# A change to a kernel

A Trainium2 kernel in Tile for eight cores. Each change is traced through the code before it is run; then its result is given, and at the end why.

## The inputs

From the reference program:

~~~python
kernel_name = 'mk_cond_resid_d1_seqx_r2_324d77'
_drawn_inputs = setup_float32
def setup_float32(seed: int=0):
    np.random.seed(seed)
    _w = jnp.asarray
    def _rec_inputs():
        import jax
        import jax.numpy as jnp
        _rk = jax.random.key(0)
        x = 7.22e-05 + 1 * jax.random.normal(jax.random.fold_in(_rk, 1), (16, 512, 1024), jnp.float32)
        _lenS = 512 - jax.random.randint(jax.random.fold_in(_rk, 7), (16,), 0, max(1, 512 // 4) + 1, jnp.int32)
        _lenS2 = 512 - jax.random.randint(jax.random.fold_in(_rk, 8), (16,), 0, max(1, 512 // 4) + 1, jnp.int32)
        cond_2048 = jax.random.bernoulli(jax.random.fold_in(_rk, 11), 0.5063, (16, 1024)).astype(jnp.float32)
        return (x, cond_2048)
    x, cond_2048 = _rec_inputs()
    def _L0_cond_setup():
        import jax, jax.numpy as jnp
        import numpy as np
        NH = 8
        NEG = -1e+30
        key = jax.random.key(0)
        k1, k2, k3, k4 = jax.random.split(key, 4)
        B, D, T = (4, 512, 1024)
        x = jax.random.normal(k1, (B, D, T), dtype=jnp.float32)
        mask = jax.random.randint(k2, (B, T), 0, 2).astype(jnp.float32)
        lim = float(np.sqrt(6.0 / (D + D)))
        Wq = jax.random.uniform(k3, (D, D), dtype=jnp.float32, minval=-lim, maxval=lim)
        Wo = jax.random.uniform(k4, (D, D), dtype=jnp.float32, minval=-lim, maxval=lim)
        return {'x': x, 'mask': mask, 'Wq': Wq, 'Wo': Wo}
    _L0_cond_all = _L0_cond_setup()
    _L0_cond_in = {k: v for k, v in _L0_cond_all.items() if k in ('Wq', 'Wo')}
    del _L0_cond_all
    return {'x': x, 'cond_2048': cond_2048, 'L0_cond_Wq': _L0_cond_in['Wq'], 'L0_cond_Wo': _L0_cond_in['Wo']}
def setup_float32(seed=0):
    import zlib
    import numpy as np
    out = dict(_drawn_inputs(seed))
    spreads = {}
    factors = {}
    for name, (base, spread) in spreads.items():
        noise = np.random.default_rng([zlib.crc32(name.encode()), seed]).standard_normal(out[name].shape)
        drawn = base * np.exp(spread * noise) if base else spread * noise
        out[name] = jnp.asarray(drawn.astype(out[name].dtype))
    for name, factor in factors.items():
        out[name] = (out[name] * factor).astype(out[name].dtype)
    return out
def setup_inputs():
    return {k: jnp.asarray(v).astype(jnp.bfloat16) for k, v in setup_float32(0).items()}
~~~

## The kernel

This version passes the check below.

~~~python
import numpy as np
from concourse import mybir
from concourse.libnrt import get_dma_mask_from_physical, logical_to_physical_core_id
BF = mybir.dt.bfloat16
F16 = mybir.dt.float16
F32 = mybir.dt.float32
I32 = mybir.dt.int32
U16 = mybir.dt.uint16
U32 = mybir.dt.uint32
AF = mybir.ActivationFunctionType
ALU = mybir.AluOpType
AX = mybir.AxisListType
ET = mybir.EngineType
NB = 2
H = 8
DK = 64
D = 512
T = 1024
NS = 576
UCOL = 0
SCALE = 0.125
NEG = -1e30
NRC = NB * 3 * 4
TINY = 1e-30
QC = [[(0, 224), (224, 224), (448, 128)], [(0, 224), (224, 192), (416, 160)]]
TC = [[(0, 368), (368, 400), (768, 256)], [(0, 368), (368, 352), (720, 304)]]
TG = [[372, 402, 258], [372, 354, 306]]
GROUPS = ((1, 2), (4, 6), (5, 3, 7))
FINE = ((1,), (2,), (4,), (6,), (5,), (3,), (7,))
NSW = 128
def input_shard_spec():
    return {
        "x": (("core_a", "core_b", "hbm"), None, None),
        "cond_2048": (("core_a", "core_b", "hbm"), None),
    }
def _consts():
    p = np.arange(128)
    cols = {}
    parts = []
    at = 0
    def put(name, a):
        nonlocal at
        a = np.asarray(a, dtype=np.float32)
        cols[name] = (at, at + a.shape[1])
        parts.append(a)
        at += a.shape[1]
    put("ident", np.eye(128))
    put("upper", (p[:, None] < p[None, :]))
    put("half", np.stack([np.broadcast_to(((p % 16) // 8 == h)[None, :], (128, 128)) for h in range(2)], 1).reshape(128, 256))
    put("sel", np.stack([(p[:, None] == 2 * np.arange(64)[None, :] + h) for h in range(2)], 1).reshape(128, 128))
    put("iota16", np.broadcast_to(np.arange(16)[None], (128, 16)))
    put("iotac", np.broadcast_to(np.arange(36)[None], (128, 36)))
    put("tval", p[:, None] * 8 + np.arange(8)[None])
    lim = np.zeros((128, NB, 8))
    for b in range(NB):
        for c, (t0, tw) in enumerate(TC[b]):
            t = p[:, None] * 8 + np.arange(8)[None]
            lim[:, b][(t >= t0) & (t < t0 + tw)] = QC[b][c][0] + QC[b][c][1]
    put("limit", lim.reshape(128, NB * 8))
    put("slot", np.stack([p, 128 + p, 256 + p, 384 + p, 512 + p % 64], 1))
    return np.concatenate(parts, 1).astype(np.float16), cols
def dense(tc, nc, m_in, xs, wqT, woT, ident, early, slots, open_link, groups, link, links, out):
    HT = T // 2
    land = [slots(early[pr], 0, 2 * HT) for pr in range(2)]
    def view(core, b, half, pr):
        return out[core * NB + b].rearrange("(a p) t -> p a t", p=128)[:, 2 * pr:2 * pr + 2, half * HT:(half + 1) * HT]
    def send(b, half, y):
        open_link(f"d{b}{half}", (0, 1), land=land)
        cc = link[0]
        for pr in range(2):
            sems = link[1][pr]
            for arm in tc.SwitchCoreId([ET.Pool, ET.SP], n=NSW):
                me = arm.logical % 8
                root = logical_to_physical_core_id(arm.logical - me, arm.node_id_4)
                if me == 0:
                    cc.wait_entry_barrier(synchronizes=[])
                    nc.gpsimd.dma_start(out=view(0, b, half, pr), in_=y[pr][:])
                    for i, g in enumerate(groups(pr)):
                        tot = sum(bin(get_dma_mask_from_physical(logical_to_physical_core_id(arm.logical + r, arm.node_id_4), root)).count("1") for r in g)
                        cc.wait_inc(sems[i], tot, acquire=[land[pr][:, r - 1] for r in g])
                        for r in g:
                            nc.gpsimd.dma_start(out=view(r, b, half, pr), in_=land[pr][:, r - 1].rearrange("p (a t) -> p a t", a=2))
                else:
                    mask = get_dma_mask_from_physical(int(arm) % 128, root)
                    cc.remote_dma(land[pr][:, me - 1], y[pr][:].rearrange("p a t -> p (a t)"), remote_sem=sems[[me in g for g in groups(pr)].index(True)], pid=root % 8, routing_id=arm.pa.rid, dma_engine_mask=mask)
    with tc.sbuf_pool(name="dense", bufs=1) as dp, tc.sbuf_pool(name="dense2", bufs=2) as d2, tc.psum_pool(name="dps", bufs=2) as ps:
        ones = dp.tile([1, 128], BF, name="d_ones")
        nc.vector.memset(ones[:], 1.0)
        for b in range(NB):
            mrow = dp.tile([1, T], BF, name="d_mrow")
            mcol = dp.tile([128, 8], BF, name="d_mcol")
            nc.gpsimd.dma_start(out=mrow[:], in_=m_in[b:b + 1, :])
            nc.gpsimd.dma_start(out=mcol[:], in_=m_in[b].rearrange("(a p) -> p a", p=128))
            rmask = dp.tile([128, 8], F32, name="d_rmask")
            nc.vector.tensor_copy(out=rmask[:], in_=mcol[:])
            cm = dp.tile([128, T], F32, name="d_cm")
            for i in range(2):
                mp = ps.tile([128, 512], F32, name="d_mp", tag="a")
                nc.tensor.matmul(mp[:], lhsT=ones[:], rhs=mrow[:, 512 * i:512 * i + 512], start=True, stop=True)
                nc.vector.tensor_copy(out=cm[:, 512 * i:512 * i + 512], in_=mp[:])
            bias = dp.tile([128, T], F32, name="d_bias")
            nc.vector.tensor_scalar(out=bias[:], in0=cm[:], scalar1=1.0, scalar2=-NEG, op0=ALU.subtract, op1=ALU.mult)
            qd = dp.tile([128, 4, T], BF, name="d_q")
            vd = dp.tile([128, 8, D], BF, name="d_v")
            for hp in range(4):
                for i in range(2):
                    qp = ps.tile([128, 512], F32, name="d_qp", tag="a")
                    for dt in range(4):
                        nc.tensor.matmul(qp[:], lhsT=wqT[:, dt, 128 * hp:128 * hp + 128], rhs=xs[b][:, dt, 512 * i:512 * i + 512], start=dt == 0, stop=dt == 3)
                    nc.vector.tensor_copy(out=qd[:, hp, 512 * i:512 * i + 512], in_=qp[:])
            for tt in range(8):
                vp = ps.tile([128, 512], F32, name="d_vp", tag="a")
                for dt in range(4):
                    nc.tensor.matmul(vp[:], lhsT=xs[b][:, dt, 128 * tt:128 * tt + 128], rhs=wqT[:, dt], start=dt == 0, stop=dt == 3)
                nc.vector.tensor_copy(out=vd[:, tt], in_=vp[:])
            for qt in range(8):
                if qt % 4 == 0:
                    y = [d2.tile([128, 2, HT], BF, name=f"d_y{pr}") for pr in range(2)]
                ctx = d2.tile([128, D], BF, name="d_ctx")
                for h in range(H):
                    r = slice(64 * (h % 2), 64 * (h % 2) + 64)
                    sp = ps.tile([128, 2, 512], F32, name="d_s", tag="s")
                    for i in range(2):
                        nc.tensor.matmul(sp[:, i], lhsT=qd[r, h // 2, 128 * qt:128 * qt + 128], rhs=qd[r, h // 2, 512 * i:512 * i + 512], start=True, stop=True)
                    L = d2.tile([128, T], F32, name="d_L")
                    nc.vector.scalar_tensor_tensor(out=L[:], in0=sp[:].rearrange("p a k -> p (a k)"), scalar=0.125, in1=cm[:], op0=ALU.mult, op1=ALU.mult)
                    nc.vector.tensor_tensor(out=L[:], in0=L[:], in1=bias[:], op=ALU.add)
                    nc.vector.tensor_scalar(out=L[:], in0=L[:], scalar1=rmask[:, qt:qt + 1], scalar2=None, op0=ALU.mult)
                    mx = d2.tile([128, 3], F32, name="d_mx")
                    nc.vector.reduce_max(out=mx[:, 0:1], in_=L[:], axis=AX.X)
                    nc.vector.tensor_scalar_mul(out=mx[:, 1:2], in0=mx[:, 0:1], scalar1=-1.0)
                    P = d2.tile([128, T], BF, name="d_P")
                    nc.scalar.activation(out=P[:], in_=L[:], func=AF.Exp, bias=mx[:, 1:2], accum_out=mx[:, 2:3])
                    tp = ps.tile([128, 8, 128], BF, name="d_tp", tag="t")
                    for kt in range(8):
                        nc.tensor.transpose(tp[:, kt], P[:, 128 * kt:128 * kt + 128], ident[:])
                    PT = d2.tile([128, 8, 128], BF, name="d_PT")
                    nc.scalar.copy(out=PT[:], in_=tp[:])
                    cx = ps.tile([128, 512], F32, name="d_cx", tag="a")
                    for kt in range(8):
                        nc.tensor.matmul(cx[:, 0:64], lhsT=PT[:, kt], rhs=vd[:, kt, 64 * h:64 * h + 64], start=kt == 0, stop=kt == 7)
                    rs = d2.tile([128, 1], F32, name="d_rs")
                    nc.vector.reciprocal(rs[:], mx[:, 2:3])
                    nc.vector.tensor_scalar(out=ctx[:, 64 * h:64 * h + 64], in0=cx[:, 0:64], scalar1=rs[:], scalar2=None, op0=ALU.mult)
                tp = ps.tile([128, 8, 128], BF, name="d_tp", tag="t")
                for hp in range(4):
                    nc.tensor.transpose(tp[:, hp], ctx[:, 128 * hp:128 * hp + 128], ident[:])
                cT = d2.tile([128, 4, 128], BF, name="d_cT")
                nc.scalar.copy(out=cT[:], in_=tp[:, 0:4])
                for mt in range(4):
                    op = ps.tile([128, 512], F32, name="d_op", tag="a")
                    for hp in range(4):
                        nc.tensor.matmul(op[:, 0:128], lhsT=woT[:, hp, 128 * mt:128 * mt + 128], rhs=cT[:, hp], start=hp == 0, stop=hp == 3)
                    nc.vector.tensor_tensor(out=y[mt // 2][:, mt % 2, 128 * (qt % 4):128 * (qt % 4) + 128], in0=op[:, 0:128], in1=xs[b][:, mt, 128 * qt:128 * qt + 128], op=ALU.add)
                if qt % 4 == 3:
                    send(b, qt // 4, y)
        links.close()
def kernel(tc, ins, outs):
    nc = tc.nc
    out = outs[0]
    x_in, m_in, wq_in, wo_in = ins["x"], ins["cond_2048"], ins["L0_cond_Wq"], ins["L0_cond_Wo"]
    carr, cc_cols = _consts()
    ctab = nc.inline_tensor(carr)
    from contextlib import ExitStack
    es = ExitStack()
    with es:
        recvp = es.enter_context(tc.sbuf_pool(name="recv", bufs=1))
        cp = es.enter_context(tc.sbuf_pool(name="const", bufs=1))
        fast = es.enter_context(ExitStack())
        wp = fast.enter_context(tc.sbuf_pool(name="work", bufs=1))
        xp = fast.enter_context(tc.sbuf_pool(name="xi", bufs=5))
        bp = fast.enter_context(tc.sbuf_pool(name="batch", bufs=2))
        pp = fast.enter_context(tc.sbuf_pool(name="probs", bufs=4))
        ps_s = fast.enter_context(tc.psum_pool(name="ps_s", bufs=2))
        ps_v = fast.enter_context(tc.psum_pool(name="ps_v", bufs=2))
        ps_m = fast.enter_context(tc.psum_pool(name="ps_m", bufs=2))
        NCH = NB * 6
        w0, w1, w2 = (2 * t for _, t in TC[0])
        early = [recvp.tile([128, 7 * (w0 + w1)], BF, name=f"early{pr}") for pr in range(2)]
        late = [recvp.tile([128, 7 * w2], BF, name=f"late{pr}") for pr in range(2)]
        next0 = [recvp.tile([128, 7 * 2 * TC[1][0][1]], BF, name=f"next{pr}") for pr in range(2)]
        def slots(tile, at, w):
            return tile[:, 7 * at:7 * (at + w)].rearrange("p (r w) -> p r w", r=7)
        recv = [slots(early[pr], 0, w0) for pr in range(2)] + [slots(early[pr], w0, w1) for pr in range(2)] + [slots(late[pr], 0, w2) for pr in range(2)]
        recv += [slots(next0[pr], 0, 2 * TC[1][0][1]) for pr in range(2)]
        n1, n2 = (2 * TC[1][c][1] for c in (1, 2))
        recv += [slots(early[pr], 0, n1) for pr in range(2)] + [slots(early[pr], n1, n2) for pr in range(2)]
        mk = cp.tile([128, NB, 8], BF, name="mk")
        ct = cp.tile([128, carr.shape[1]], F16, name="ct")
        xs = [cp.tile([128, 4, T], BF, name=f"x{b}") for b in range(NB)]
        wq = xp.tile([128, 4, D], BF, name="wq", tag="xi")
        wo = xp.tile([128, 4, D], BF, name="wo", tag="xi")
        with tc.manual_schedule(engines={ET.SP}):
            nc.sync.dma_start(out=mk[:], in_=m_in.rearrange("b (p j) -> p b j", j=8))
            nc.sync.dma_start(out=ct[:], in_=ctab[:, :])
            for pr in range(2):
                nc.sync.dma_start(out=xs[0][:, 2 * pr:2 * pr + 2], in_=x_in[0, 256 * pr:256 * (pr + 1), :].rearrange("(a p) t -> p a t", p=128))
                nc.sync.dma_start(out=wq[:, :, 256 * pr:256 * pr + 256], in_=wq_in.rearrange("(a p) i -> p a i", p=128)[:, :, 256 * pr:256 * pr + 256])
            for pr in range(2):
                nc.sync.dma_start(out=xs[1][:, 2 * pr:2 * pr + 2], in_=x_in[1, 256 * pr:256 * (pr + 1), :].rearrange("(a p) t -> p a t", p=128))
            nc.sync.dma_start(out=wo[:], in_=wo_in.rearrange("(a p) i -> p a i", p=128))
        def cst(name, lo=0, hi=None):
            a, b = cc_cols[name]
            return ct[:, a + lo:(b if hi is None else a + hi)]
        junk = cp.tile([128, 128], BF, name="junk")
        nc.vector.memset(junk[:].bitcast(U32), 0)
        one8 = cp.tile([128, 8], F32, name="one8")
        nc.vector.memset(one8[:], 1.0)
        onem = cp.tile([128, 128], F16, name="onem")
        nc.vector.memset(onem[:], 1.0)
        ident = cp.tile([128, 128], BF, name="ident")
        fold = cp.tile([128, 64], BF, name="fold")
        wqT = cp.tile([128, 4, D], BF, name="wqT")
        woT = cp.tile([128, 4, D], BF, name="woT")
        V = [wp.tile([128, 5, 4, 130], BF, name=f"V{b}") for b in range(NB)]
        qT = [wp.tile([128, 4, NS], BF, name=f"qT{b}") for b in range(NB)]
        oc = [wp.tile([128, 2, NS + 1, 2], BF, name=f"oc{b}") for b in range(NB)]
        def clear_pads(b):
            nc.gpsimd.memset(V[b][:, 4].rearrange("p a b -> p (a b)").bitcast(U32), 0)
        def warm(n):
            for _ in range(n):
                wt = ps_v.tile([128, 512], F32, name="wt", tag="pv")
                nc.tensor.matmul(wt[:], lhsT=junk[:, 0:128], rhs=junk[:].unsqueeze(1).to_broadcast([128, 4, 128]), start=True, stop=True)
        rcs = cp.tile([128, NRC, 2, 2], F32, name="rcs")
        nc.gpsimd.memset(rcs[:], 1.0)
        goods = cp.tile([128, NRC * 4 + 2 * NB * 8], F16, name="goods")
        cs = cp.tile([128, NB, 8], F16, name="cs")
        rowtot = cp.tile([128, NB], F16, name="rowtot")
        offs = cp.tile([128, 2, NB], F32, name="offs")
        vi = cp.tile([128, NB, 8], I32, name="vi")
        ab = cp.tile([128, 2, NB, 8], I32, name="ab")
        abf = cp.tile([128, 2, NB, 8], F16, name="abf")
        tm = cp.tile([128, NB, 8], F16, name="tm")
        gidx = [cp.tile([128, 36], U16, name=f"gidx{b}") for b in range(NB)]
        uidx = [[cp.tile([128, -(-TG[b][c] // 16)], U16, name=f"uidx{b}_{c}") for c in range(3)] for b in range(NB)]
        valid = cp.tile([128, NB, 5], F32, name="valid")
        vm = cp.tile([128, NB, 8], F16, name="vm")
        def number_slots():
            for b in range(NB):
                nc.vector.tensor_tensor_scan(out=cs[:, b], data0=one8[:], data1=mk[:, b], initial=0.0, op0=ALU.mult, op1=ALU.add)
            nc.vector.tensor_copy(out=rowtot[:], in_=cs[:, :, 7])
            off = ps_m.tile([128, 2, NB], F32, name="off", tag="m")
            nc.tensor.matmul(off[:, 0], lhsT=cst("upper"), rhs=rowtot[:], start=True, stop=True)
            nc.tensor.matmul(off[:, 1], lhsT=onem[:], rhs=rowtot[:], start=True, stop=True)
            nc.vector.tensor_tensor(out=tm[:], in0=mk[:], in1=cst("tval").unsqueeze(1).to_broadcast([128, NB, 8]), op=ALU.mult)
            nc.vector.tensor_copy(out=ident[:], in_=cst("ident"))
            nc.vector.tensor_tensor(out=fold[:], in0=ident[:, 0:64], in1=ident[:, 64:128], op=ALU.add)
            nc.vector.tensor_copy(out=offs[:], in_=off[:])
            nc.vector.scalar_tensor_tensor(out=vi[:], in0=cs[:], scalar=-1.0, in1=offs[:, 0].unsqueeze(2).to_broadcast([128, NB, 8]), op0=ALU.add, op1=ALU.add)
            nc.vector.tensor_scalar(out=ab[:, 0], in0=vi[:], scalar1=4, scalar2=None, op0=ALU.arith_shift_right)
            nc.vector.tensor_scalar(out=ab[:, 1], in0=vi[:], scalar1=15, scalar2=None, op0=ALU.bitwise_and)
            nc.vector.tensor_copy(out=abf[:], in_=ab[:])
        bmr = [cp.tile([128, 8, 8, 16], F16, name=f"bmr{b}") for b in range(NB)]
        am = [cp.tile([128, 8, 36], F16, name=f"am{b}") for b in range(NB)]
        um = [cp.tile([128, 2, 128], F16, name=f"um{b}") for b in range(NB)]
        def gather_digits(b):
            bm = cp.tile([128, 8, 16], F16, name=f"bm{b}")
            nc.vector.tensor_tensor(out=bm[:], in0=cst("iota16").unsqueeze(1).to_broadcast([128, 8, 16]), in1=abf[:, 1, b].unsqueeze(2).to_broadcast([128, 8, 16]), op=ALU.is_equal)
            nc.vector.tensor_tensor(out=am[b][:], in0=cst("iotac").unsqueeze(1).to_broadcast([128, 8, 36]), in1=abf[:, 0, b].unsqueeze(2).to_broadcast([128, 8, 36]), op=ALU.is_equal)
            nc.vector.tensor_tensor(out=bm[:], in0=bm[:], in1=tm[:, b].unsqueeze(2).to_broadcast([128, 8, 16]), op=ALU.mult)
            nc.vector.tensor_copy(out=bmr[b][:], in_=bm[:].unsqueeze(2).to_broadcast([128, 8, 8, 16]))
        def gather_index_sum(b, gp):
            for j in range(8):
                nc.tensor.matmul(gp, lhsT=bmr[b][:, j].rearrange("p a c -> p (a c)"), rhs=am[b][:, j], start=j == 0, stop=j == 7)
        def output_digits(b):
            nc.vector.scalar_tensor_tensor(out=vm[:, b], in0=vi[:, b], scalar=1.0, in1=mk[:, b], op0=ALU.add, op1=ALU.mult)
            for h in range(2):
                nc.vector.tensor_tensor(out=um[b][:, h].rearrange("p (a j) -> p a j", j=8), in0=vm[:, b].unsqueeze(1).to_broadcast([128, 16, 8]), in1=cst("half", 128 * h, 128 * h + 128).rearrange("p (a j) -> p a j", j=8), op=ALU.mult)
        def gather_index_store(b, gp):
            nc.vector.tensor_scalar(out=gidx[b][:], in0=gp, scalar1=float(T - 1), scalar2=0.0, op0=ALU.min, op1=ALU.max)
        def output_index_sum(b, up):
            for h in range(2):
                nc.tensor.matmul(up, lhsT=um[b][:, h], rhs=cst("sel", 64 * h, 64 * h + 64), start=h == 0, stop=h == 1)
        def output_index_store(b, up):
            for c in range(3):
                w = uidx[b][c].shape[1]
                lo = TC[b][c][0] // 16
                top = float(QC[b][c][0] + QC[b][c][1])
                m = min(w, 64 - lo)
                if m < w:
                    nc.vector.memset(uidx[b][c][:], 0)
                nc.vector.tensor_scalar(out=uidx[b][c][:, 0:m], in0=up[:, lo:lo + m], scalar1=top, scalar2=0.0, op0=ALU.min, op1=ALU.max)
        def transpose_weight(src, dst, its, acts):
            for it in its:
                tp = ps_m.tile([128, D], BF, name="tp", tag="m")
                for ot in range(4):
                    nc.tensor.transpose(tp[:, 128 * ot:128 * (ot + 1)], src[:, ot, 128 * it:128 * (it + 1)], ident[:])
                if it in acts:
                    nc.scalar.copy(out=dst[:, it], in_=tp[:])
                else:
                    nc.vector.tensor_copy(out=dst[:, it], in_=tp[:])
        xc = [None] * NB
        xsum = cp.tile([128, NB, 4], F32, name="xsum")
        mean = cp.tile([128, NB, 4], BF, name="mean")
        uni1 = cp.tile([128, 4], BF, name="uni1")
        xi = {}
        def interleave(b, dt, act):
            pr, e = dt // 2, dt % 2
            if e == 0:
                xi[b, pr] = xp.tile([128, T, 2], BF, name="xi", tag="xi")
            if act:
                nc.scalar.activation(out=xi[b, pr][:, :, e], in_=xs[b][:, dt], func=AF.Copy, accum_out=xsum[:, b, dt:dt + 1])
            else:
                nc.vector.tensor_scalar(out=xi[b, pr][:, :, e], in0=xs[b][:, dt], scalar1=1.0, scalar2=None, op0=ALU.mult, op1=ALU.add, accum_out=xsum[:, b, dt:dt + 1])
        def gather_x_slot(b):
            xc[b] = bp.tile([128, 2, NS, 2], BF, name="xc")
        def gather_x(b, pr):
            nc.gpsimd.indirect_copy(
                out=xc[b][:, pr, 0:NS, :].bitcast(U32).rearrange("p a b -> p (a b)"),
                data=xi[b, pr][:].bitcast(U32).rearrange("p a b -> p (a b)"),
                idxs=gidx[b][:, 0:36], i_know_this_is_slow=True)
        def mark_valid(b):
            nc.vector.tensor_scalar(out=valid[:, b], in0=cst("slot"), scalar1=offs[:, 1, b:b + 1], scalar2=None, op0=ALU.is_lt)
        def valid_columns(b):
            nc.gpsimd.tensor_copy(out=V[b][:, 0:4, :, 0:130:129], in_=valid[:, b, 0:4].unsqueeze(2).unsqueeze(3).to_broadcast([128, 4, 4, 2]))
            for e in range(2):
                r = slice(64 * e, 64 * e + 64)
                nc.gpsimd.tensor_copy(out=V[b][r, 4, :, 129 * e:129 * e + 1], in_=valid[r, b, 4:5].unsqueeze(1).to_broadcast([64, 4, 1]))
        def vproj(b, vp, st, dts):
            if st == 4:
                for dt in dts:
                    for e in range(2):
                        c = slice(64 * e, 64 * e + 64)
                        nc.tensor.matmul(vp[c].rearrange("p (h d) -> p h d", h=4)[:, :, c], lhsT=xc[b][:, dt // 2, 512:576, dt % 2], rhs=wqT[:, dt].rearrange("p (h d) -> p h d", h=4)[:, :, c], start=dt == 0, stop=dt == 3)
                return
            for dt in dts:
                nc.tensor.matmul(vp, lhsT=xc[b][:, dt // 2, 128 * st:128 * (st + 1), dt % 2], rhs=wqT[:, dt], start=dt == 0, stop=dt == 3)
        def vstore(b, vp, st, act):
            v3 = vp.rearrange("p (h d) -> p h d", h=4)
            vld = valid[:, b, st:st + 1]
            if st < 4:
                if act:
                    nc.scalar.activation(out=V[b][:, st, :, 1:129], in_=v3, func=AF.Copy, scale=vld)
                else:
                    nc.vector.tensor_scalar(out=V[b][:, st, :, 1:129], in0=v3, scalar1=vld, scalar2=None, op0=ALU.mult)
            else:
                for e in range(2):
                    r = slice(64 * e, 64 * e + 64)
                    if act:
                        nc.scalar.activation(out=V[b][r, st, :, 1 + 64 * e:65 + 64 * e], in_=v3[r, :, 64 * e:64 * e + 64], func=AF.Copy, scale=vld[r])
                    else:
                        nc.vector.tensor_scalar(out=V[b][r, st, :, 1 + 64 * e:65 + 64 * e], in0=v3[r, :, 64 * e:64 * e + 64], scalar1=vld[r], scalar2=None, op0=ALU.mult)
        def transpose_q(b, hp, act, pool=None):
            pool, w, tag = pool or (ps_m, 320, "m")
            tf = pool.tile([128, w], F32, name="tq", tag=tag)
            tp = tf[:, 0:256].bitcast(BF)
            for st in range(4):
                nc.tensor.transpose(tp[:, 128 * st:128 * (st + 1)], V[b][:, st, hp, 1:129], ident[:])
            nc.tensor.matmul(tf[:, 256:320], lhsT=V[b][:, 4, hp, 1:129], rhs=fold[:], start=True, stop=True)
            if act and hp == 1:
                nc.scalar.copy(out=qT[b][:, hp, 0:512], in_=tp)
                nc.scalar.copy(out=qT[b][:, hp, 512:576], in_=tf[:, 256:320])
            else:
                nc.vector.tensor_copy(out=qT[b][:, hp, 0:512], in_=tp)
                nc.vector.tensor_copy(out=qT[b][:, hp, 512:576], in_=tf[:, 256:320])
        def uniform_sum(qm):
            for mt in range(4):
                for dt in range(4):
                    nc.tensor.matmul(qm[:, NB * mt:NB * mt + NB], lhsT=wqT[:, dt, 128 * mt:128 * (mt + 1)], rhs=mean[:, :, dt], start=dt == 0, stop=dt == 3)
        def uniform_rows(s, row):
            s.ctxT = bp.tile([128, 4, s.qn + 1], BF, name="ctxTu", tag="ctxT")
            nc.vector.tensor_copy(out=s.ctxT[:, :, UCOL], in_=row)
        VALUES = -2
        class Chunk:
            def __init__(s, b, c):
                s.b, s.c = b, c
                s.q0, s.qn = QC[b][c]
                s.nt = -(-s.qn // 128)
                s.at = [ti * (s.qn - 128) for ti in range(s.nt)]
                s.kpt = 4 if s.qn <= 128 else 2
                s.u = 1 if c == 0 else 0
                s.P = {}
                s.g = {}
                s.y = {}
                s.ctxT = None
            def units(s):
                u = [(s, hp, k0) for hp in range(4) for k0 in range(0, 4, s.kpt)]
                u.insert(2 if s.c == 0 else 0, (s, -1, 0))
                return u
        def fill(u):
            s, hp, k0 = u
            b, q0, qn = s.b, s.q0, s.qn
            if hp == VALUES:
                vt = ps_s.tile([128, 2, 512], F32, name="s", tag="s")
                n = 2 if k0 < 4 else 1
                for i in range(n):
                    vproj(1, vt[:, i], k0 + i, range(4))
                for i in range(n):
                    vstore(1, vt[:, i], k0 + i, True)
                return
            sp = ps_s.tile([128, 2, 512], F32, name="s", tag="s")
            if hp < 0:
                for h, e in ((0, 0), (2, 1), (1, 0), (3, 1), (2, 0), (0, 1), (3, 0), (1, 1)):
                    r = slice(64 * e, 64 * e + 64)
                    nc.tensor.matmul(sp[r, h // 2, (h % 2) * qn:(h % 2 + 1) * qn], lhsT=qT[b][r, h, 512:576], rhs=qT[b][r, h, q0:q0 + qn], start=True, stop=True)
                P = pp.tile([128, 4, qn], BF, name="P4", bufs=2)
                nc.scalar.activation(out=P[:].rearrange("p (a b) q -> p a (b q)", a=2), in_=sp[:, :, 0:2 * qn], func=AF.Exp, scale=SCALE)
                s.P4 = P
            else:
                for kt in range(s.kpt):
                    for e in range(2):
                        r = slice(64 * e, 64 * e + 64)
                        nc.tensor.matmul(sp[:, e, kt * qn:(kt + 1) * qn], lhsT=qT[b][r, hp, 128 * (k0 + kt):128 * (k0 + kt + 1)], rhs=qT[b][r, hp, q0:q0 + qn], start=True, stop=True)
                P = pp.tile([128, 2, s.kpt, qn], BF, name="P", tag="P")
                nc.scalar.activation(out=P[:].rearrange("p e k q -> p e (k q)"), in_=sp[:, :, 0:s.kpt * qn], func=AF.Exp, scale=SCALE)
                s.P[hp, k0] = P
        def pv(s, hp):
            b = s.b
            o2 = ps_v.tile([128, 2, 130], F32, name="pv", tag="pv")
            s.cn = getattr(s, "cn", {})
            cn = s.cn[hp] = bp.tile([128, 2, 2, DK], BF, name="cn")
            rc = rcs[:, (b * 3 + s.c) * 4 + hp]
            nt, w = s.nt, 128
            for ti in range(nt):
                o = s.at[ti]
                for e in range(2):
                    for kt in range(5):
                        src = s.P[hp, kt // s.kpt * s.kpt][:, e, kt % s.kpt, o:o + w] if kt < 4 else s.P4[:, hp, o:o + w]
                        nc.tensor.matmul(o2[0:w, ti, 65 * e:65 * e + 65], lhsT=src, rhs=V[b][:, kt, hp, 65 * e:65 * e + 65], start=kt == 0, stop=kt == 4)
            nc.vector.reciprocal(rc[:, 0:nt], o2[0:w, 0:nt, 0:130:129])
            nc.vector.tensor_tensor(out=cn[0:w, 0:nt], in0=o2[0:w, 0:nt, 1:129].rearrange("p t (e d) -> p t e d", e=2), in1=rc[:, 0:nt].unsqueeze(3).to_broadcast([w, nt, 2, DK]), op=ALU.mult)
        def tail(s, hp, act=False):
            if s.ctxT is None:
                s.ctxT = bp.tile([128, 4, s.qn], BF, name="ctxT", tag=f"ctxT")
            tp = ps_m.tile([128, s.qn], BF, name="tc", tag="m")
            for ti in range(s.nt):
                nc.tensor.transpose(tp[:, s.at[ti]:s.at[ti] + 128], s.cn[hp][:, ti].rearrange("p e d -> p (e d)"), ident[:])
            if act:
                nc.scalar.copy(out=s.ctxT[:, hp, s.u:], in_=tp[:])
            else:
                nc.vector.tensor_copy(out=s.ctxT[:, hp, s.u:], in_=tp[:])
        def wo_part(s, pr, op, hps):
            for e in range(2):
                for hp in hps:
                    wo_piece(s, pr, op[:, e], e, hp)
        def wo_piece(s, pr, op, e, hp):
            nc.tensor.matmul(op, lhsT=woT[:, hp, 256 * pr + 128 * e:256 * pr + 128 * e + 128], rhs=s.ctxT[:, hp], start=hp == 0, stop=hp == 3)
        def wo_proj(s, pr):
            op = ps_m.tile([128, 2, s.qn + s.u], F32, name="op", tag="m")
            wo_part(s, pr, op, range(4))
            spread(s, pr, op[:], pr == 1 and s.c == 1 and s.b == 0)
        def wo_start(s, pr):
            w = s.qn + s.u
            s.op = [ps_m.tile([128, w], F32, name="op", tag="m"), ps_v.tile([128, w], F32, name="opv", tag="pv")]
            for e, hp in ((0, 0), (0, 1), (0, 2), (1, 0)):
                wo_piece(s, pr, s.op[e][:], e, hp)
        def wo_more(s, pr):
            for hp in (1, 2):
                wo_piece(s, pr, s.op[1][:], 1, hp)
        def wo_rest(s, pr):
            b, q0 = s.b, s.q0
            for e in range(2):
                wo_piece(s, pr, s.op[e][:], e, 3)
            put = oc[b][:, pr, 1 + q0 - s.u:1 + q0 + s.qn, :]
            for e in range(2):
                nc.vector.tensor_copy(out=put[:, :, e], in_=s.op[e][:])
        def spread(s, pr, op, act):
            b, c, q0, qn = s.b, s.c, s.q0, s.qn
            put = oc[b][:, pr, 1 + q0 - s.u:1 + q0 + qn, :].rearrange("p q e -> p e q")
            if act:
                nc.scalar.copy(out=put, in_=op)
            else:
                nc.vector.tensor_copy(out=put, in_=op)
        def pick(s, pr):
            b, c, q0, qn = s.b, s.c, s.q0, s.qn
            g = bp.tile([128, TG[b][c], 2], BF, name=f"g{b}{c}", tag="g", bufs=2)
            nc.gpsimd.indirect_copy(
                out=g[:].bitcast(U32).rearrange("p a b -> p (a b)"),
                data=oc[b][:, pr, 0:1 + q0 + qn].bitcast(U32).rearrange("p a b -> p (a b)"),
                idxs=uidx[b][c][:], i_know_this_is_slow=True)
            s.g[pr] = g
        def finish(s, pr):
            b, c = s.b, s.c
            t0, tw = TC[b][c]
            y = s.y.get(pr)
            if y is None:
                y = s.y[pr] = bp.tile([128, 2, tw], BF, name=f"y{b}{c}", tag="y", bufs=3)
            cut = tw // 4 if pr == 0 else 0
            for a, lo, hi in ((0, 0, tw), (1, 0, cut), (1, cut, tw)):
                eng = nc.vector if (b, c) == (1, 2) or pr == 0 and hi - lo != tw - cut else nc.gpsimd
                if hi > lo:
                    eng.tensor_tensor(out=y[:, a, lo:hi], in0=xs[b][:, 2 * pr + a, t0 + lo:t0 + hi], in1=s.g[pr][:, lo:hi, a], op=ALU.add)
            ship((s.b * 3 + s.c) * 2 + pr, s.b, s.c, pr, y)
        bads = cp.tile([128, 8, 1], F32, name="bads")
        bad = cp.tile([128, 1], F32, name="bad")
        def check_mask():
            mm = cp.tile([128, NB, 8], F32, name="mm")
            nc.vector.tensor_tensor(out=mm[:], in0=mk[:], in1=mk[:], op=ALU.mult)
            g0 = NRC * 4
            nc.vector.tensor_tensor(out=goods[:, g0:g0 + 16], in0=mm[:].rearrange("p b j -> p (b j)"), in1=mk[:].rearrange("p b j -> p (b j)"), op=ALU.is_equal)
            nc.vector.tensor_tensor(out=goods[:, g0 + 16:g0 + 32], in0=cst("limit"), in1=vm[:].rearrange("p b j -> p (b j)"), op=ALU.is_ge)
        total = []
        def count_bad():
            nc.vector.tensor_scalar(out=goods[:, 0:NRC * 4], in0=rcs[:].rearrange("p n t e -> p (n t e)"), scalar1=TINY, scalar2=None, op0=ALU.is_ge)
            count = cp.tile([128, 1], F32, name="count")
            nc.vector.reduce_sum(out=count[:], in_=goods[:], axis=AX.X)
            count16 = cp.tile([128, 1], F16, name="count16")
            nc.vector.tensor_copy(out=count16[:], in_=count[:])
            total.append(ps_m.tile([128, 1], F32, name="total", tag="m"))
            nc.tensor.matmul(total[0][:], lhsT=onem[:], rhs=count16[:], start=True, stop=True)
        def tell_bad():
            nc.vector.tensor_scalar(out=bad[:], in0=total[0][:], scalar1=float(128 * goods.shape[1]), scalar2=None, op0=ALU.is_lt)
            cb = link[0]
            inc = cb.remote_dma_broadcast_einops(bads[:], bad[:], remote_sem=cb.sems[-1], repeat="R p f -> S p R f")
            cb.wait_inc(cb.sems[-1], inc, acquire=[bads[:]])
        def out_view(core, b, c, pr):
            t0, tw = TC[b][c]
            return out[core * NB + b].rearrange("(a p) t -> p a t", p=128)[:, 2 * pr:2 * pr + 2, t0:t0 + tw]
        link = [None, None]
        links = es.enter_context(ExitStack())
        def groups(k):
            return GROUPS if k % 2 or k == 4 else FINE
        def open_link(n, ks, extra=0, land=None):
            links.close()
            link[0] = links.enter_context(tc.collective(replica_groups=[list(range(8))], shared_outs=([recv[k] for k in ks] if land is None else land) + [bads[:]] * extra, sems=sum(len(groups(k)) for k in ks) + extra, stream=f"s{n}"))
            link[1] = {}
            for k in ks:
                at = sum(len(groups(j)) for j in ks if j < k)
                link[1][k] = link[0].sems[at:at + len(groups(k))]
        def ship(k, b, c, pr, y):
            yf = y[:].rearrange("p a t -> p (a t)")
            cc, gs = link[0], groups(k)
            sems = link[1][k]
            for arm in tc.SwitchCoreId([ET.Pool, ET.SP], n=NSW):
                me = arm.logical % 8
                root = logical_to_physical_core_id(arm.logical - me, arm.node_id_4)
                if me == 0:
                    cc.wait_entry_barrier(synchronizes=[])
                    nc.sync.dma_start(out=out_view(0, b, c, pr), in_=y[:])
                    for i, g in enumerate(gs):
                        tot = sum(bin(get_dma_mask_from_physical(logical_to_physical_core_id(arm.logical + r, arm.node_id_4), root)).count("1") for r in g)
                        cc.wait_inc(sems[i], tot, acquire=[recv[k][:, r - 1] for r in g])
                        for r in g:
                            nc.sync.dma_start(out=out_view(r, b, c, pr), in_=recv[k][:, r - 1].rearrange("p (a t) -> p a t", a=2))
                else:
                    mask = get_dma_mask_from_physical(int(arm) % 128, root)
                    cc.remote_dma(recv[k][:, me - 1], yf, remote_sem=sems[[me in g for g in gs].index(True)], pid=root % 8, routing_id=arm.pa.rid, dma_engine_mask=mask)
        with tc.manual_schedule(engines={ET.PE, ET.DVE, ET.Activation, ET.Pool}):
            clear_pads(0)
            open_link(0, range(8))
            warm(6)
            number_slots()
            warm(8)
            gather_digits(0)
            gp = ps_m.tile([128, 36], F32, name="gp", tag="m")
            gather_index_sum(0, gp[:])
            gather_index_store(0, gp[:])
            interleave(0, 0, True)
            interleave(0, 1, True)
            gather_x_slot(0)
            gather_x(0, 0)
            transpose_weight(wq, wqT, (0, 1), (1,))
            interleave(0, 2, True)
            interleave(0, 3, False)
            gather_x(0, 1)
            for b in range(NB):
                mark_valid(b)
                if b == 1:
                    clear_pads(1)
                valid_columns(b)
            warm(5)
            chunks = [Chunk(b, c) for b in range(NB) for c in range(3)]
            units = [u for s in chunks for u in s.units()]
            nv = units.index((chunks[2], -1, 0))
            units[nv:nv] = [(chunks[1], VALUES, 2)]
            va = [ps_s.tile([128, 2, 512], F32, name="s", tag="s") for _ in range(2)]
            vps = [va[0][:, 0], va[0][:, 1], va[1][:, 0]]
            gather_digits(1)
            for b in range(NB):
                output_digits(b)
            vproj(0, vps[0], 0, (0, 1))
            transpose_weight(wq, wqT, (2,), (2,))
            vproj(0, vps[1], 1, (0, 1))
            transpose_weight(wq, wqT, (3,), ())
            for st in (3, 4):
                vp = ps_m.tile([128, D], F32, name="vp", tag="m")
                vps.append(vp[:])
            for st in range(2, 5):
                vproj(0, vps[st], st, (0, 1))
            misc = ps_v.tile([128, 256], F32, name="misc", tag="pv")
            gp, ups, qmp = misc[:, 0:36], [misc[:, 64 + 64 * b:128 + 64 * b] for b in range(NB)], misc[:, 192:200]
            interleave(1, 0, True)
            interleave(1, 1, False)
            gather_x_slot(1)
            interleave(1, 2, True)
            interleave(1, 3, True)
            nc.vector.tensor_scalar_mul(out=mean[:], in0=xsum[:], scalar1=1.0 / T)
            for st in (0, 1, 4, 2, 3):
                vproj(0, vps[st], st, (2, 3))
            gather_index_sum(1, gp)
            for b in range(NB):
                output_index_sum(b, ups[b])
            uniform_sum(qmp)
            for st in (0, 1, 4, 2, 3):
                vstore(0, vps[st], st, st in (0, 1, 3))
            gather_index_store(1, gp)
            for pr in range(2):
                gather_x(1, pr)
            extra = {}
            def place(i, f):
                extra.setdefault(i, []).append(f)
            for hp in range(4):
                transpose_q(0, hp, True, (ps_v, 512, "pv") if hp == 2 else None)
            qm2 = qmp.rearrange("p (m b) -> p b m", b=NB)
            uniform_rows(chunks[0], qm2[:, 0])
            nc.vector.tensor_copy(out=uni1[:], in_=qm2[:, 1])
            for b in range(NB):
                output_index_store(b, ups[b])
            fill(units[0])
            def values(st, pool, tag):
                vq = pool.tile([128, 512], F32, name="vq", tag=tag)
                vproj(1, vq[:], st, range(4))
                vstore(1, vq[:], st, False)
            place(3, lambda: values(0, ps_v, "pv"))
            place(5, lambda: values(1, ps_m, "m"))
            place(7, lambda: values(4, ps_m, "m"))
            place(0, lambda: transpose_weight(wo, woT, (0, 1), ()))
            place(1, lambda: transpose_weight(wo, woT, (2, 3), ()))
            place(26, lambda: uniform_rows(chunks[3], uni1[:]))
            place(34, check_mask)
            plan = {}
            def at(i, order, f, *args):
                plan.setdefault(i, []).append((order, len(plan.get(i, [])), f, args))
            for i, u in enumerate(units):
                if i:
                    at(i - 1, 1, fill, u)
            for i, (s, hp, k0) in enumerate(units):
                if hp < 0 or k0 + s.kpt < 4:
                    continue
                ok = max(i, units.index((s, -1, 0)))
                if s is chunks[-1] and hp > 0:
                    if hp < 3:
                        at(ok + 1, 4, pv, s, hp)
                    if hp == 2:
                        at(ok + 1, 2, tail, s, 1)
                    continue
                if hp < 3:
                    at(ok + 1, 4, pv, s, hp)
                    at(ok + 3, 3.9 if hp == 2 and i + 2 < len(units) and units[i + 2][1] != VALUES and s.kpt < 4 else 5, tail, s, hp)
                    continue
                if units[i + 1][1] == VALUES:
                    at(ok + 1, 0, pv, s, 3)
                    at(ok + 2, 0, tail, s, 3)
                    at(ok + 2, 6, wo_proj, s, 0)
                    at(ok + 2, 6.1, pick, s, 0)
                    at(ok + 3, 6, wo_proj, s, 1)
                    at(ok + 4, 2, finish, s, 0)
                    at(ok + 4, 2.1, pick, s, 1)
                    at(ok + 5, 2, finish, s, 1)
                else:
                    at(ok + 1, 4, pv, s, 3)
                    at(ok + 2, 5.1, wo_start, s, 0)
                    at(ok + 2, 5.2, tail, s, 3)
                    at(ok + 2, 5.3, wo_more, s, 0)
                    at(ok + 3, 5.3, wo_rest, s, 0)
                    at(ok + 3, 5.4, pick, s, 0)
                    at(ok + 4, 3.9, finish, s, 0)
                    at(ok + 6, 3.5, wo_proj, s, 1)
                    at(ok + 6, 6.1, pick, s, 1)
                    at(ok + 7, 2, finish, s, 1)
                if s.b == 1:
                    k = 8 + 2 * s.c
                    at(ok + 7, 6, open_link, k, (k, k + 1), k // 10)
            for hp, (i, order) in enumerate(((20, 5.5), (21, 3), (22, 3), (23, 3))):
                at(i, order, transpose_q, 1, hp, False)
            for i in sorted(extra):
                for f in extra[i]:
                    at(i, 3, f)
            for i in sorted(plan):
                for order, n, f, args in sorted(plan[i], key=lambda p: p[:2]):
                    f(*args)
            s = chunks[-1]
            ops = [ps_s.tile([128, 2, 512], F32, name="s", tag="s")]
            wo_part(s, 0, ops[0][:, :, 0:s.qn], (0, 1))
            pv(s, 3)
            tail(s, 2, True)
            ops.append(ps_s.tile([128, 2, 512], F32, name="s", tag="s"))
            wo_part(s, 1, ops[1][:, :, 0:s.qn], (0, 1))
            for pr in range(2):
                wo_part(s, pr, ops[pr][:, :, 0:s.qn], (2,))
            tail(s, 3)
            for pr in range(2):
                wo_part(s, pr, ops[pr][:, :, 0:s.qn], (3,))
                put = oc[1][:, pr, 1 + s.q0:1 + s.q0 + s.qn, :]
                nc.vector.tensor_copy(out=put[:, :, 0], in_=ops[pr][:, 0, 0:s.qn])
                nc.scalar.copy(out=put[:, :, 1], in_=ops[pr][:, 1, 0:s.qn])
            count_bad()
            for pr in range(2):
                pick(s, pr)
            finish(s, 0)
            tell_bad()
            finish(s, 1)
        links.close()
        anybad = cp.tile([128, 1], F32, name="anybad")
        nc.vector.reduce_sum(out=anybad[:], in_=bads[:].rearrange("p r f -> p (r f)"), axis=AX.X)
        anyi = cp.tile([128, 1], I32, name="anyi")
        nc.vector.tensor_copy(out=anyi[:], in_=anybad[:])
        fast.close()
        flag = nc.values_load(anyi[0:1, 0:1], min_val=0, max_val=8)
        with tc.If(flag > 0):
            dense(tc, nc, m_in, xs, wqT, woT, ident, early, slots, open_link, groups, link, links, out)
~~~

## The check

Each version is built for the chip and then run in the instruction-level simulator with its race detector on. The run must end, and the outputs must be finite and agree with the reference within bounds. A version can fail by a data race, a semaphore race, a deadlock, NaN or inf, wrong values, a read of memory that it has not written, or a refusal by the build. The simulator fills memory that was never written with NaN and refuses most reads of bytes that still belong to an earlier tile. Tile gives a tile its slot at its first write; tiles of one tag take their slots in the order in which the code first writes them, while other ready work may be reordered; a deadlock over slots is found when the kernel is built.

## Change 1, to the kernel above

~~~diff
--- before.py
+++ after.py
@@ -46,11 +46,11 @@
         at += a.shape[1]
     put("ident", np.eye(128))
     put("upper", (p[:, None] < p[None, :]))
-    put("half", np.stack([np.broadcast_to(((p % 16) // 8 == h)[None, :], (128, 128)) for h in range(2)], 1).reshape(128, 256))
-    put("sel", np.stack([(p[:, None] == 2 * np.arange(64)[None, :] + h) for h in range(2)], 1).reshape(128, 128))
     put("iota16", np.broadcast_to(np.arange(16)[None], (128, 16)))
     put("iotac", np.broadcast_to(np.arange(36)[None], (128, 36)))
     put("tval", p[:, None] * 8 + np.arange(8)[None])
+    put("half", np.stack([np.broadcast_to(((p % 16) // 8 == h)[None, :], (128, 128)) for h in range(2)], 1).reshape(128, 256))
+    put("sel", np.stack([(p[:, None] == 2 * np.arange(64)[None, :] + h) for h in range(2)], 1).reshape(128, 128))
     lim = np.zeros((128, NB, 8))
     for b in range(NB):
         for c, (t0, tw) in enumerate(TC[b]):
@@ -192,8 +192,11 @@
         wo = xp.tile([128, 4, D], BF, name="wo", tag="xi")
         with tc.manual_schedule(engines={ET.SP}):
             nc.sync.dma_start(out=mk[:], in_=m_in.rearrange("b (p j) -> p b j", j=8))
-            nc.sync.dma_start(out=ct[:], in_=ctab[:, :])
+            first = cc_cols["tval"][1]
+            nc.sync.dma_start(out=ct[:, 0:first], in_=ctab[:, 0:first])
             for pr in range(2):
+                if pr:
+                    nc.sync.dma_start(out=ct[:, first:], in_=ctab[:, first:])
                 nc.sync.dma_start(out=xs[0][:, 2 * pr:2 * pr + 2], in_=x_in[0, 256 * pr:256 * (pr + 1), :].rearrange("(a p) t -> p a t", p=128))
                 nc.sync.dma_start(out=wq[:, :, 256 * pr:256 * pr + 256], in_=wq_in.rearrange("(a p) i -> p a i", p=128)[:, :, 256 * pr:256 * pr + 256])
             for pr in range(2):
@@ -242,9 +245,9 @@
             off = ps_m.tile([128, 2, NB], F32, name="off", tag="m")
             nc.tensor.matmul(off[:, 0], lhsT=cst("upper"), rhs=rowtot[:], start=True, stop=True)
             nc.tensor.matmul(off[:, 1], lhsT=onem[:], rhs=rowtot[:], start=True, stop=True)
-            nc.vector.tensor_tensor(out=tm[:], in0=mk[:], in1=cst("tval").unsqueeze(1).to_broadcast([128, NB, 8]), op=ALU.mult)
             nc.vector.tensor_copy(out=ident[:], in_=cst("ident"))
             nc.vector.tensor_tensor(out=fold[:], in0=ident[:, 0:64], in1=ident[:, 64:128], op=ALU.add)
+            nc.vector.tensor_tensor(out=tm[:], in0=mk[:], in1=cst("tval").unsqueeze(1).to_broadcast([128, NB, 8]), op=ALU.mult)
             nc.vector.tensor_copy(out=offs[:], in_=off[:])
             nc.vector.scalar_tensor_tensor(out=vi[:], in0=cs[:], scalar=-1.0, in1=offs[:, 0].unsqueeze(2).to_broadcast([128, NB, 8]), op0=ALU.add, op1=ALU.add)
             nc.vector.tensor_scalar(out=ab[:, 0], in0=vi[:], scalar1=4, scalar2=None, op0=ALU.arith_shift_right)
@@ -253,12 +256,12 @@
         bmr = [cp.tile([128, 8, 8, 16], F16, name=f"bmr{b}") for b in range(NB)]
         am = [cp.tile([128, 8, 36], F16, name=f"am{b}") for b in range(NB)]
         um = [cp.tile([128, 2, 128], F16, name=f"um{b}") for b in range(NB)]
-        def gather_digits(b):
+        def gather_digits(b, eng):
             bm = cp.tile([128, 8, 16], F16, name=f"bm{b}")
-            nc.vector.tensor_tensor(out=bm[:], in0=cst("iota16").unsqueeze(1).to_broadcast([128, 8, 16]), in1=abf[:, 1, b].unsqueeze(2).to_broadcast([128, 8, 16]), op=ALU.is_equal)
-            nc.vector.tensor_tensor(out=am[b][:], in0=cst("iotac").unsqueeze(1).to_broadcast([128, 8, 36]), in1=abf[:, 0, b].unsqueeze(2).to_broadcast([128, 8, 36]), op=ALU.is_equal)
-            nc.vector.tensor_tensor(out=bm[:], in0=bm[:], in1=tm[:, b].unsqueeze(2).to_broadcast([128, 8, 16]), op=ALU.mult)
-            nc.vector.tensor_copy(out=bmr[b][:], in_=bm[:].unsqueeze(2).to_broadcast([128, 8, 8, 16]))
+            eng.tensor_tensor(out=bm[:], in0=cst("iota16").unsqueeze(1).to_broadcast([128, 8, 16]), in1=abf[:, 1, b].unsqueeze(2).to_broadcast([128, 8, 16]), op=ALU.is_equal)
+            eng.tensor_tensor(out=am[b][:], in0=cst("iotac").unsqueeze(1).to_broadcast([128, 8, 36]), in1=abf[:, 0, b].unsqueeze(2).to_broadcast([128, 8, 36]), op=ALU.is_equal)
+            eng.tensor_tensor(out=bm[:], in0=bm[:], in1=tm[:, b].unsqueeze(2).to_broadcast([128, 8, 16]), op=ALU.mult)
+            eng.tensor_copy(out=bmr[b][:], in_=bm[:].unsqueeze(2).to_broadcast([128, 8, 8, 16]))
         def gather_index_sum(b, gp):
             for j in range(8):
                 nc.tensor.matmul(gp, lhsT=bmr[b][:, j].rearrange("p a c -> p (a c)"), rhs=am[b][:, j], start=j == 0, stop=j == 7)
@@ -291,6 +294,7 @@
                     nc.vector.tensor_copy(out=dst[:, it], in_=tp[:])
         xc = [None] * NB
         xsum = cp.tile([128, NB, 4], F32, name="xsum")
+        xrest = cp.tile([128, 1], F32, name="xrest")
         mean = cp.tile([128, NB, 4], BF, name="mean")
         uni1 = cp.tile([128, 4], BF, name="uni1")
         xi = {}
@@ -302,6 +306,11 @@
                 nc.scalar.activation(out=xi[b, pr][:, :, e], in_=xs[b][:, dt], func=AF.Copy, accum_out=xsum[:, b, dt:dt + 1])
             else:
                 nc.vector.tensor_scalar(out=xi[b, pr][:, :, e], in0=xs[b][:, dt], scalar1=1.0, scalar2=None, op0=ALU.mult, op1=ALU.add, accum_out=xsum[:, b, dt:dt + 1])
+        def interleave_both(cut):
+            xi[0, 0] = xp.tile([128, T, 2], BF, name="xi", tag="xi")
+            nc.scalar.activation(out=xi[0, 0][:, :, 0], in_=xs[0][:, 0], func=AF.Copy, accum_out=xsum[:, 0, 0:1])
+            nc.scalar.activation(out=xi[0, 0][:, 0:cut, 1], in_=xs[0][:, 1, 0:cut], func=AF.Copy, accum_out=xsum[:, 0, 1:2])
+            nc.vector.tensor_scalar(out=xi[0, 0][:, cut:, 1], in0=xs[0][:, 1, cut:], scalar1=1.0, scalar2=None, op0=ALU.mult, op1=ALU.add, accum_out=xrest[:])
         def gather_x_slot(b):
             xc[b] = bp.tile([128, 2, NS, 2], BF, name="xc")
         def gather_x(b, pr):
@@ -538,15 +547,14 @@
         with tc.manual_schedule(engines={ET.PE, ET.DVE, ET.Activation, ET.Pool}):
             clear_pads(0)
             open_link(0, range(8))
+            warm(5)
+            number_slots()
             warm(6)
-            number_slots()
-            warm(8)
-            gather_digits(0)
+            gather_digits(0, nc.vector)
+            interleave_both(256)
             gp = ps_m.tile([128, 36], F32, name="gp", tag="m")
             gather_index_sum(0, gp[:])
             gather_index_store(0, gp[:])
-            interleave(0, 0, True)
-            interleave(0, 1, True)
             gather_x_slot(0)
             gather_x(0, 0)
             transpose_weight(wq, wqT, (0, 1), (1,))
@@ -558,14 +566,14 @@
                 if b == 1:
                     clear_pads(1)
                 valid_columns(b)
-            warm(5)
+            warm(6)
             chunks = [Chunk(b, c) for b in range(NB) for c in range(3)]
             units = [u for s in chunks for u in s.units()]
             nv = units.index((chunks[2], -1, 0))
             units[nv:nv] = [(chunks[1], VALUES, 2)]
             va = [ps_s.tile([128, 2, 512], F32, name="s", tag="s") for _ in range(2)]
             vps = [va[0][:, 0], va[0][:, 1], va[1][:, 0]]
-            gather_digits(1)
+            gather_digits(1, nc.gpsimd)
             for b in range(NB):
                 output_digits(b)
             vproj(0, vps[0], 0, (0, 1))
@@ -583,7 +591,8 @@
             interleave(1, 1, False)
             gather_x_slot(1)
             interleave(1, 2, True)
-            interleave(1, 3, True)
+            interleave(1, 3, False)
+            nc.vector.tensor_tensor(out=xsum[:, 0, 1:2], in0=xsum[:, 0, 1:2], in1=xrest[:], op=ALU.add)
             nc.vector.tensor_scalar_mul(out=mean[:], in0=xsum[:], scalar1=1.0 / T)
             for st in (0, 1, 4, 2, 3):
                 vproj(0, vps[st], st, (2, 3))
~~~

### Trace

1. The diff, hunk by hunk.
 - `_consts`: "half" and "sel" move behind "tval"; column offsets change, the total width does not.
 - Loads: `ct` arrives in two DMAs, columns `0:first` before x, and `first:` between the two halves of `xs[0]`/`wq`.
 - `number_slots`: the `tm` product moves behind `ident` and `fold`.
 - `gather_digits(b, eng)`: engine is a parameter; batch 1 runs on GpSimd.
 - New tile `xrest` [128,1] F32, and `interleave_both(cut)`, which writes `xi[0,0]`, `xsum[:,0,0:2]`, `xrest`.
 - Schedule: warm counts 6/8/5 become 5/6/6; `interleave_both(256)` goes before `gp`; the two `interleave(0, 0/1, True)` calls go.
 - `interleave(1, 3, ...)` moves to Vector; an add of `xrest` into `xsum[:,0,1:2]` precedes `mean`.

2. Constant offsets. `put` records `cols[name]` from the running `at`: ident 0:128, upper 128:256, iota16 256:272, iotac 272:308, tval 308:316, half 316:572, sel 572:700, limit 700:716, slot 716:721. `first = cc_cols["tval"][1]` = 316. The DMAs cover 0:316 and 316:721, hence every column once. `cst` looks names up in the same dictionary: `cst("half", 128*h, 128*h+128)` gives 316..572 for h = 0,1, and `cst("sel", 64*h, 64*h+64)` gives 572..700. `kernel` takes `carr, cc_cols = _consts()` before the loads. No literal column index appears elsewhere.

3. Split load. Does a reader of the second part run before it lands? Readers of 316: are `output_digits` (half), `output_index_sum` (sel), `mark_valid` (slot), `check_mask` (limit). Tile tracks read-after-write on `ct` and issues the waits for the two DMAs; both are written in program order before all readers. On the queue, the second load waits for nothing computed. The SP manual block has only input loads, so no cycle forms. DRAM source slices are in range: 316 of 721. Closed.

4. `tm` order. It reads `mk`, a bf16 tile, and `cst("tval")`, and writes `tm`, first read in `gather_digits`. The moved line is still within `number_slots`, ahead of that. `off` in PSUM is still read by the `offs` copy after. Closed.

5. GpSimd for `gather_digits(1, nc.gpsimd)`. Operands: `cst` (F16, SBUF), `abf` (F16, SBUF), `tm` (F16, SBUF), `bm`, `am[1]`, `bmr[1]` (F16, SBUF); none in PSUM, which the Trainium skill's PSUM page forbids to GpSimd. `is_equal` with F16 output on a GpSimd tensor_tensor: is it legal? The existing kernel runs only `add` and copies with GpSimd. The GPSIMD page describes `TENSOR_TENSOR` as a software loop on the cores in fp32 and names add only; elementwise max is listed in its selection table as something slower there, not refused. No line shown bars compare or mult.
 Values: iota up to 35 and tval up to 1023 are exact in F16; 0/1 times t is exact; result is the same as on Vector.
 Ordering between GpSimd instructions: the third reads `bm` from the first, in the same partitions, thus the same core; Tile supplies the wait in any case.

6. Queue order with Pool. Manual order of the compute on Pool: `clear_pads(0)`, `rcs` memset, `gather_x(0,0)`, `gather_x(0,1)`, `valid_columns(0)`, `clear_pads(1)`, `valid_columns(1)`, then the four digit operations, then `gather_x(1,0)`. Do the digits need anything later on Pool? They need `abf` and `tm` from `number_slots` and ct `0:316`. `gather_index_sum(1, gp)` on PE waits on `bmr[1]`, `am[1]`; `gather_index_store(1)` on DVE waits on PE; `gather_x(1)` follows on Pool, after the digits. PE before `gather_index_sum(1)` holds vproj for batch 0, needing `xc[0]` from earlier Pool gathers. No backward edge. Closed.

7. `xi` slots: pool `xi` has 5 buffers of one tag: wq, wo, xi[0,0], xi[0,1], xi[1,0] fill five; xi[1,1] takes a slot once its holder's last reader is done. First writes in code order: wq, wo (SP), then xi[0,0] in `interleave_both`, xi[0,1] in `interleave(0,2)`, then xi[1,0], xi[1,1]. Same sequence as before. The wq transposes (2,) and (3,) precede `interleave(1,2)` on PE. Their copies stand on ACT (it=2) and DVE (it=3), ahead of the xi[1,1] writes. `interleave(1,3,False)` now puts the second half on DVE, after `interleave(1,1,False)`; the reading transposes are on PE before. Closed.

8. `interleave_both(256)` coverage. Column e=0: 0:1024 by ACT. e=1: 0:256 by ACT, 256:1024 by DVE, from `xs[0][:,1]`. All bytes written, none twice. `xi[b, pr][:].bitcast(U32)` in `gather_x(0,0)` waits on all three. `xs[0][:,0:2]` is the first load. DVE order: digits(0), then the DVE part, then `gather_index_store(0)`, which awaits PE; nothing in the DVE part waits on PE. Fine.

9. The sums. `accum_out=xsum[:,0,1:2]` on ACT holds the sum over 0:256, `xrest` over 256:1024. With `op1=ALU.add` the accumulation form matches the existing line. Does the accumulator overwrite or add onto an unset value? Every xsum column is written by a single instruction in the passing form too, never cleared, so overwriting is what its correctness requires. The add on DVE, in place, before `mean`: sum 256 + 768 = 1024 elements, then scaled by 1/T. Both operands are F32 SBUF from partition 0. `interleave(1,3,False)` writes `xsum[:,1,3]` before `mean` on DVE. All eight entries are written.

10. Tag "m" of `ps_m` (2 buffers): `off`, `gp`, `tp`... `interleave_both` takes no PSUM; `off` is released after `offs`. Order unchanged. `warm` uses tag "pv", each `wt` overwritten at once and never read; the counts alter only how many. `misc` follows on the same tag. Does DVE block on ps_m? `vp` st 3 and 4 hold both m slots until `vstore`; between them PE runs `gather_index_sum(1)` into `misc` in pv. `vstore` for st 4, on DVE, precedes `gather_index_store(1)`; st 3 goes on ACT. The DVE work before these is interleave(1,1), (1,3), the add, mean: all depend on loads and ACT sums. ACT's `interleave(1,0)` and (1,2) need only loads and slots. Closed.

11. Space: `xrest` adds 4 bytes per partition before padding; nothing else grows. The total was not formed since growth is tiny.

12. Weighing. No removed wait or buffer reuse appears. The riskiest new access is the split sum of `xsum[:,0,1:2]`, closed by `in0=xsum[:, 0, 1:2], in1=xrest[:], op=ALU.add` ahead of `mean`; next is compare on GpSimd, for which only builder legality leaves a residue of doubt. The forecast is a pass.

Verdict before the run: it passes the check (chance of passing: 85 in 100).

### Result

The version was refused by the build.

~~~text
AssertionError: tensor_tensor on nc.gpsimd: is_equal with in0 dt.float16, in1 dt.float16 and out dt.float16 has no Pool-engine datapath: with a floating-point out the Pool engine runs only pow, or add, subtract and mult on floating-point inputs (neuron-cc: NCC_IBIR766 "the Pool engine only supports pow/add/subtract/mult for float TensorTensor", or NCC_IXCG966 / NCC_IXCG083 when in0 is a 32- or 64-bit integer); use nc.vector.tensor_tensor
~~~

## Trying a fix

The build refuses `tensor_tensor` on `nc.gpsimd` with `is_equal` when the inputs and output are float16: with a floating-point output the Pool engine runs only pow, or add, subtract and mult on floating-point inputs. The change made the engine a parameter of `gather_digits` and calls `gather_digits(1, nc.gpsimd)`. Its first two lines compare `cst("iota16")` and `cst("iotac")` with `abf` and write `bm` and `am[b]`, all F16, so both are outside that list. Step 5 of the trace asked about this form and accepted it. A repair can take both comparisons off Pool. The `mult` by `tm` is on the list and the widening copy is no `tensor_tensor`, so both can stay on the engine parameter, which keeps part of batch 1's digit work on Pool. `abf` and `tm` need no new dtype.

~~~diff
--- before.py
+++ after.py
@@ -259,6 +259,6 @@
         def gather_digits(b, eng):
             bm = cp.tile([128, 8, 16], F16, name=f"bm{b}")
-            eng.tensor_tensor(out=bm[:], in0=cst("iota16").unsqueeze(1).to_broadcast([128, 8, 16]), in1=abf[:, 1, b].unsqueeze(2).to_broadcast([128, 8, 16]), op=ALU.is_equal)
-            eng.tensor_tensor(out=am[b][:], in0=cst("iotac").unsqueeze(1).to_broadcast([128, 8, 36]), in1=abf[:, 0, b].unsqueeze(2).to_broadcast([128, 8, 36]), op=ALU.is_equal)
+            nc.vector.tensor_tensor(out=bm[:], in0=cst("iota16").unsqueeze(1).to_broadcast([128, 8, 16]), in1=abf[:, 1, b].unsqueeze(2).to_broadcast([128, 8, 16]), op=ALU.is_equal)
+            nc.vector.tensor_tensor(out=am[b][:], in0=cst("iotac").unsqueeze(1).to_broadcast([128, 8, 36]), in1=abf[:, 0, b].unsqueeze(2).to_broadcast([128, 8, 36]), op=ALU.is_equal)
             eng.tensor_tensor(out=bm[:], in0=bm[:], in1=tm[:, b].unsqueeze(2).to_broadcast([128, 8, 16]), op=ALU.mult)
             eng.tensor_copy(out=bmr[b][:], in_=bm[:].unsqueeze(2).to_broadcast([128, 8, 8, 16]))
~~~

Both comparisons return to the engine that ran them in the passing kernel; Pool keeps a float16 `mult`, which the message permits, and a broadcast copy. The new dependence runs from Vector's `bm` to Pool's product. Vector reaches it after `mark_valid`, without waiting for later Pool work, so no cycle arises, and no tile is added. The remaining risk is a fault that the refusal hid, in the split load or the divided sum. A pass is likely. Chance of passing: 88 in 100.

The patched version passed the check.

The pass confirms that, with both comparisons on Vector, the build accepts the F16 `mult` and the broadcast copy on Pool, and that the split load and the divided sum hold in the simulator; the patched version was not run on a chip. The patch cures the fault. It gives up moving batch 1's two comparisons to Pool. The change's other hunks passed only together, so none is proven alone.

## Why change 1 failed

The rule comes from the build's own assertion and goes by operation and dtype, not by whether the values are exact or the operands lie in SBUF: a Pool `tensor_tensor` with a floating-point output may not compare. Before the change both lines named `nc.vector`, and batch 0's call still passes it.

On a chip. The build refuses this version, so no program exists and nothing reaches a chip.

The trace in hindsight. Step 5 went wrong. It asked the right question, "is it legal?", then closed it with "No line shown bars compare or mult", which took silence for permission. Exact values, its next point, do not make an operation legal on an engine.

The printed code gave a warning: before the change every Pool compute line is a `memset`, a `tensor_copy`, an `indirect_copy` or the `ALU.add` in `finish`, while every `is_equal`, `is_ge` and `is_lt` is on `nc.vector`. The change brought the first compare on Pool. Step 12 reduced this to "a residue of doubt" and ranked the split sum above it; the patched version kept that sum and passed.

Step 5's statement that the kernel "runs only `add` and copies with GpSimd" also overlooks the memsets. Step 6 puts the `rcs` memset in the manual Pool order after `clear_pads(0)`, but the code writes `nc.gpsimd.memset(rcs[:], 1.0)` before that manual block opens. Step 8 calls `xs[0][:,0:2]` the first load, though `mk` and the first part of `ct` are issued ahead of it. Step 10 says that the DVE work before the `vstore` calls depends only on loads and ACT sums, but `interleave(1, 3, False)` also writes `xi[1,1]`, the sixth tile of a tag with five slots, and so waits for the readers of an earlier tile. The refusal turns on none of these four slips.

To carry over. When a change moves a `tensor_tensor` from VectorE to GpSimd, check each line's operation against its dtypes: by this message, a `tensor_tensor` with a floating-point output on Pool admits only pow, or add, subtract and mult on floating-point inputs, so a `tensor_tensor` compare such as `is_equal` must stay on VectorE.
